# A change to a kernel

A Trainium2 kernel in raw Bass. Each change is traced through the code before it is run; then its result is given, and at the end why.

## The inputs

From the reference program:

~~~python
kernel_name = 'mk_gnn_preln_d2_gnn_r8_9d28d5'
~~~

The reference program's inputs, by name, type and shape:

~~~text
x: float32 [3125, 512]
src: int32 [50000]
dst: int32 [50000]
L0_gnn_Wq: float32 [512, 512]
L0_gnn_bq: float32 [512]
L0_gnn_Wk: float32 [512, 512]
L0_gnn_bk: float32 [512]
L0_gnn_Wo: float32 [512, 512]
L0_gnn_bo: float32 [512]
L1_gnn_W1: float32 [512, 512]
L1_gnn_b1: float32 [512]
L1_gnn_W2: float32 [512, 512]
L1_gnn_b2: float32 [512]
~~~

## The kernel

This version passes the check below. Parts that the changes do not touch are left out, as marked.

~~~python
def build(nc, io):
    import concourse.bass as bass
    from concourse import mybir
    from contextlib import ExitStack
    F32, F32R, BF16, F16, I32 = mybir.dt.float32, mybir.dt.float32r, mybir.dt.bfloat16, mybir.dt.float16, mybir.dt.int32
    ALU, ACT, AX = mybir.AluOpType, mybir.ActivationFunctionType, mybir.AxisListType
    N, D = io["x"].shape
    E = io["src"].shape[0]
    H = 8
    DH = D // H
    WIN = 125
    NW = N // WIN
# ... lines 13 to 15 left out
    CT = 17
# ... lines 17 to 35 left out
    with ctx:
# ... lines 37 to 48 left out
            arena = under_rows.enter_context(nc.sbuf_tensor("arena", [128, 2 * CT * D], F32))
# ... lines 50 to 166 left out
        turn = [wide[2][:, i * 512:(i + 1) * 512] for i in range(2)]
        sums = ctx.enter_context(nc.psum_tensor("sums", [128, 1024], F32))
        halves = sums[0:WIN, :].rearrange("p (u c) -> p u c", u=2)[:, :, 0:HD + HH]
        denp, accp = [halves[:, :, 0:HH], halves[:, :, HD:HD + HH]], [halves[:, :, HH:HH + HD], halves[:, :, 0:HD]]
        tiny = sums[:, 512 + HD + HH:1024]
        ends_T = turn[0][0:H, 0:256].rearrange("p (k n) -> p k n", k=2)
        carry = turn[0][:, 256:256 + 2 * H].rearrange("p (k h) -> p k h", k=2)
        whole_turn = turn[1][0:H, 0:256].rearrange("p (k n) -> p k n", k=2)
        alphap = turn[1][0:WIN, 256:256 + H]
        aggp = sums[0:WIN, 0:D]
        degp = turn[1][0:WIN, KC * WIN:KC * WIN + 1]
        copied = [wide[k][:, D:2 * D] for k in range(2)]
        late_iota = sums[:, 512:512 + WIN]
        totp = tiny[:, 0:2 * NW].rearrange("p (j w) -> p j w", j=2)
        table_rows = sums[0:1, 0:2 * len(KEPT) * GTAB]
        assert 2 * len(KEPT) * GTAB <= 512
        turned_keys = [sums[:, 0:COLS], sums[:, COLS:2 * COLS]]
        bias_parts = sem("bias_parts")
        XG = 5
        XT = NW // XG
        COUNTED = 5
        NORMS = [(0, 1), (1, 2), (2, XG)]
        ROOTS_AT, NORM_AT = {1: 1, 6: 2}, {3: 1, 8: 2}
        ROW_SPLIT = [(0, 112), (112, WIN)]
        x_in, w_in, bias_in, ends_in = [sem(f"x_in{n}") for n in range(XG)], sem("w_in"), sem("bias_in"), sem("ends_in")
        part_ready, rest_ready, attn_second = sem("part_ready"), sem("rest_ready"), sem("attn_second")
        consts = sem("consts")
        pool_step = sem("pool_step")
        step = sem("step")
        endf_ready, side_done, tot_ready, tot_free = sem("endf_ready"), sem("side_done"), sem("tot_ready"), sem("tot_free")
        sort_ready = sem("sort_ready")
        key_step = [sem("key_step0"), sem("key_step1")]
        keys_turned = [sem("keys_turned0"), sem("keys_turned1")]
        sorted_keys = [sem("sorted_keys0"), sem("sorted_keys1")]
        stored_keys = [sem("stored_keys0"), sem("stored_keys1")]
        sorted_nodes, stored_nodes = sem("sorted_nodes"), sem("stored_nodes")
        tabs_done = sem("tabs_done")
        var_ready, std_ready, norm_ready = sem("var_ready"), sem("std_ready"), sem("norm_ready")
        def node_sems(p, *more):
            return {n: sem(f"{p}_{n}") for n in ("turn_ready", "col_ready", "sum_ready", "out_ready", "out_free", "step", *more)}
        s1, s3, s5 = node_sems("qk", "turn_free", "row_ready", "k_ready"), node_sems("wo", "turn_free", "sum_free", "q_step"), node_sems("fin", "row_free", "sum_free")
        store1 = [sem("store1_0"), sem("store1_1")]
        STORE1 = 2 * 16 * len(ROW_SPLIT)
        GROUPS = [(0, 2), (2, 6), (8, 8), (16, 9)]
        ROW_PARTS = [(0, 112), (112, WIN)]
        assert GROUPS[2][0] <= NW - 2 and GROUPS[-1][0] + GROUPS[-1][1] == NW
        attn_in, ATTN_FROM = [part_ready, attn_second, rest_ready, bias_parts], [NW, 0, NW, 4]
        store4 = [sem("store4_0"), sem("store4_1")]
        h2_rstd, h2_shift, table_in = (sem(n) for n in ("h2_rstd", "h2_shift", "table_in"))
        load5 = [sem("load5_0"), sem("load5_1")]
        store5 = sem("store5")
        TABLES_AT = (NW - 6, 0)
        TURN_AT = {(NW - 5, 1): 0, (NW - 4, 1): 1, (NW - 2, 0): 2, (NW - 1, 1): 3}
        KEY_TURNS = [(238, 1), (251, 0), (271, 0), (286, 0)]
        PARTS = [(0, 3), (3, 4), (7, 5), (12, CT - 12)]
        head_made, tail_made = sem("head_made"), sem("tail_made")
        PART = [max(n for n, (t0, k) in enumerate(PARTS) if t0 <= t) for t in range(CT)]
        def chunk_sems(p):
            s = {n: sem(f"{p}_{n}") for n in ("idx_ready", "decode", "oh_ready", "step",
                                              "acc_ready", "out_free")}
            if p == "ag":
                s["pk_free"], s["acc_free"] = sem("ag_pk_free"), sem("ag_acc_free")
            ready = "den_ready" if p == "at" else "out_ready"
            s[ready] = sem(f"{p}_{ready}")
            s["pk_in"] = [sem(f"{p}_pk_in{b}") for b in range(2)]
            s["rows_in"] = [[sem(f"{p}_rows_in{b}_{n}") for n in range(len(PARTS))] for b in range(2)]
            s["rows_free"] = [sem(f"{p}_rows_free{n}") for n in range(len(PARTS))]
            last = "store" if p == "at" else "kept"
            s[last] = sem(f"{p}_{last}")
            return s
        at, ag = chunk_sems("at"), chunk_sems("ag")
        list_in = [sem("list_in0"), sem("list_in1")]
        q_in = [sem("q_in0"), sem("q_in1")]
        q_free = sem("q_free")
        hot_tail_ready = sem("hot_tail_ready")
        first_hot = sem("first_hot")
        ohT_ready, wide_free, q_ready = sem("ohT_ready"), sem("wide_free"), sem("q_ready")
        rows_scaled, merge_step, acc_scaled, tail_ready, act_tail_ready = (sem(n) for n in ("rows_scaled", "merge_step", "acc_scaled", "tail_ready", "act_tail_ready"))
        act_msg_ready, msg_ready, exp_ready, msgs_free = (sem(n) for n in ("act_msg_ready", "msg_ready", "exp_ready", "msgs_free"))
        flag_step, whole_turned, whole_kept = (sem(n) for n in ("flag_step", "whole_turned", "whole_kept"))
# ... lines 247 to 253 stand in the diff
        HOT_TAIL, SCALE_AT = 6, 13
        BO_AT = 6
        SEG = [0, 2, 1, 1, 1, 1, 1, 1, 6]
        MID_SEG = 1
        EARLY = 11
        assert len(SEG) == len(Q_GROUPS) and MT <= EARLY <= sum(SEG) and sum(SEG) + MID_SEG <= CT
        STEPS, FLAG_STEPS = 2 * len(Q_GROUPS) + 9, 5
        SEG_STEP, PASSED_STEP, RES_STEP, LINKED_STEP = STEPS - 7, STEPS - 4, STEPS - 1, FLAG_STEPS - 1
        passed = {n: sem(f"{n}_passed") for n in ("sp", "pool", "dve", "pe")}
        def hold(eng, name, signal, value):
            eng.wait_ge(signal, value)
            eng.sem_inc(passed[name], 1)
        def pairs(eng, n, body):
            for t in range(n):
                body(t, t % 2, t // 2)
        def ahead(eng, n, depth, first, body):
            for d in range(depth):
                first(d, d % 2, d // 2)
            def both(t, b, i):
                first(t + depth, (b + depth) % 2, i + (b + depth) // 2)
                body(t, b, i)
            pairs(eng, n - depth, both)
            for t in range(n - depth, n):
                body(t, t % 2, t // 2)
        def given(eng, condition, body):
            if condition is True:
                body()
            elif condition is not False:
                with eng.If(condition):
                    body()
        def within(g, count):
            return True if isinstance(g, int) and g < NW else g < count
        def rounds(eng, bound, pair):
            for i in range(SURE + 1):
                pair(i)
            with eng.If(bound > 2 * SURE + 2):
                with eng.Fori(0, GMAX // 2 - SURE - 1) as k:
                    pair(k + (SURE + 1))
        def chunks(eng, count, body):
            def pair(i):
                for b in range(2):
                    given(eng, within(i * 2 + b, count), lambda: body(i * 2 + b, b, i))
            rounds(eng, count, pair)
        def pipeline(eng, count, full, tail):
            def pair(i):
                for b in range(2):
                    g = i * 2 + b
                    sure = within(g, count)
                    given(eng, sure, lambda: full(g, b, i))
                    if sure is not True:
                        with eng.If(g == count):
                            tail(g, b, i)
            rounds(eng, count + 1, pair)
        def chunk_count(eng, j):
            return eng.value_load(chunk_i[0:1, j, 2, LAG:LAG + 1], min_val=NW, max_val=GMAX - 1)
        def chunk_count_after(eng, j):
            eng.wait_ge(sort_ready, j + 1)
            return chunk_count(eng, j)
        block = ctx.enter_context(nc.Block())
        @block.sync
        def _(sp):
            for k, n in enumerate(("bq", "bk")):
                sp.dma_start(bias[k][0:BR, :], io[n].partition_broadcast(BR)).then_inc(bias_in, 16)
            for b in range(2):
                sp.dma_start(ends[:, b, :], io["src" if b == 0 else "dst"].rearrange("(p i) -> p i", i=EI)).then_inc(ends_in, 16)
            def load_x_group(n):
                tab = io["x"].rearrange("(t p) d -> p t d", p=WIN)[:, n * XT:(n + 1) * XT, :]
                for p0, p1 in ROW_SPLIT:
                    sp.dma_start(x_sb[p0:p1, n * XT:(n + 1) * XT, :], tab[p0:p1, :, :]).then_inc(x_in[n], 16)
            load_x_group(0)
            for k, n in enumerate(("Wq", "Wk")):
                sp.dma_start(w_sb[:, k, :, :], io[n].rearrange("(c p) d -> p c d", p=128)).then_inc(w_in, 16)
            for n in range(1, XG):
                load_x_group(n)
            def stored_qk(t):
                hold(sp, "sp", store1[t % 2], (t // 2 + 1) * STORE1)
                sp.sem_inc(s1["out_free"], 1)
            def store_qk(t, b, i):
                hold(sp, "sp", s1["out_ready"], t + 1)
                for p0, p1 in ROW_SPLIT:
# ... lines 334 to 447 left out
        def _(gp):
# ... lines 449 to 468 left out
            def gather(s, tab, into, g, b, first=0, end=CT):
                if first == 0:
                    hold(gp, "pool", s["idx_ready"], g + 1)
                for t in range(first, end):
                    if t == PARTS[PART[t]][0]:
# ... lines 474 to 546 left out
        def _(act):
# ... lines 548 to 638 left out
            def one(g, b, i):
                weights(g, b)
                act.wait_ge(msgs_free, g + 1)
                messages(g, b, MT, 8, act_msg_ready)
                act.wait_ge(whole_turned, g + 1)
                act.activation(whole_T, whole_turn, ACT.Copy).then_inc(whole_kept, 1)
                act.wait_ge(act_msg_ready, g * (CT - MT) + 7 - MT)
                act.sem_inc(at["rows_free"][1], 1)
                messages(g, b, 8, EARLY, act_msg_ready)
                act.wait_ge(at["acc_ready"], g + 1)
                messages(g, b, EARLY, 13, act_msg_ready)
                act.wait_ge(act_msg_ready, g * (CT - MT) + 12 - MT)
                act.sem_inc(at["rows_free"][2], 1)
                turned_fade(g, b)
                messages(g, b, 13, CT, act_msg_ready)
                act.wait_ge(act_msg_ready, (g + 1) * (CT - MT))
# ... lines 655 to 680 left out
            def make_heads(n, g, b, i):
                t0, k, part = HEADED[n]
                act.wait_ge(ag["rows_in"][b][part], (i + 1) * PARTS[part][1] * 16)
# ... lines 684 to 700 left out
        def _(pe):
# ... lines 702 to 714 left out
            for n in range(len(PARTS)):
# ... lines 716 to 784 left out
            def add_messages(g, b, t, tail=False):
# ... lines 786 to 791 left out
                elif t >= MT:
                    pe.wait_ge(act_msg_ready, g * (CT - MT) + t - MT + 1)
# ... lines 794 to 873 left out
            def agg(g, b, i):
# ... lines 875 to 877 left out
                for n, (t0, k) in enumerate(PARTS):
# ... lines 879 to 886 left out
                    last.then_inc(ag["acc_ready"] if n == len(PARTS) - 1 else ag["rows_free"][n], 1)
# ... lines 888 to 891 left out
                pe.sem_inc(ag["rows_free"][len(PARTS) - 1], 1)
# ... lines 893 to 900 left out
        def _(dve):
# ... lines 902 to 1140 left out
            def flags(g, b, scanned=lambda: None):
                st = Steps(flag_step, g, FLAG_STEPS)
                here = loc[:, b, 1:CT + 1]
                st.mark(dve.tensor_tensor(same[:, b, :], loc[:, b, 1:CT + 2], loc[:, b, 0:CT + 1], ALU.is_equal))
                st.mark(dve.tensor_tensor(sides_pen[:, b, :, :], here.unsqueeze(1).to_broadcast([128, 2, CT]),
                                          here[:, ::CT - 1].unsqueeze(2).to_broadcast([128, 2, CT]), ALU.is_equal))
                st.seen(2)
                st.then(dve.tensor_tensor(sides_pen[:, b, :, :], sides_pen[:, b, :, :], same[:, b, ::CT].unsqueeze(2).to_broadcast([128, 2, CT]), ALU.mult))
                st.then(dve.tensor_scalar(linked[:, b, :], linked[:, b, :], 1.0, BIG, ALU.subtract, ALU.mult))
                assert st.n == LINKED_STEP
                scanned()
                st.then(dve.tensor_copy(pen[:, 0:SEGS].rearrange("p (h t) -> p h t", h=H)[:, :, 1:CT], same[:, b, 1:CT].unsqueeze(1).to_broadcast([128, H, CT - 1])))
                st.end()
            dve.wait_ge(consts, 2 + 8 + 1)
            firsts = [(res[:, :, :], 0.0), (kept_sums[0][:, :], 0.0), (fade[:, :], 0.0), (others[:, :, :], 0.0),
                      (scratch[:, 0:4 * SEGS], -BIG), (from_left[:, :, :], -BIG), (from_right, -BIG)]
            for b in range(2):
                dve.wait_ge(store1[b], STORE1 * ((NW + 1 - b) // 2))
            for v, value in firsts:
                dve.memset(v, value).then_inc(step, 1)
            steps[0] += len(firsts)
            dve.wait_ge(step, steps[0])
            dve.sem_inc(at["step"], STEPS)
            dve.sem_inc(others_ready, 1)
            dve.sem_inc(merge_step, MERGE)
            dve.sem_inc(alpha_ready, 1)
            dve.sem_inc(acc_scaled, 1)
            dve.sem_inc(at["oh_ready"], 1)
            count = chunk_count(dve, 0)
            decode(at, 0, 0, 0, 5, 4)
            flags(0, 0)
            def messages(g, b, groups, ready):
                dve.wait_ge(exp_ready, g + 1)
                for t0, k in groups:
                    for u in range(2):
                        weights = den_in[1 - b][:, t0:t0 + k, u, :].unsqueeze(3).to_broadcast([128, k, HH, DH])
                        out, k_rows = (v.rearrange("p t (h d) -> p t h d", h=HH) for v in (msgs[:, t0:t0 + k, u, :], rows[:, 1 - b, t0:t0 + k, u * HD:(u + 1) * HD]))
                        last = dve.tensor_tensor(out, k_rows, weights, ALU.mult)
                    last.then_inc(ready, 1)
            def in_halves(v):
                return v.rearrange("p (u c) -> p u c", u=2)
            def merge(r, b):
                st = Steps(merge_step, r, MERGE)
                dve.wait_ge(alpha_ready, r + 1)
                dve.wait_ge(acc_scaled, r + 1)
                st.then(dve.tensor_tensor(kept_den[b], kept_den[1 - b], alpha[:, b, :], ALU.mult))
                dve.wait_ge(at["acc_ready"], r + 1)
                st.mark(dve.tensor_tensor(in_halves(kept_den[b]), in_halves(kept_den[b]), denp[b], ALU.add))
                st.mark(dve.tensor_tensor(in_halves(kept_sums[b][:, 0:D]), in_halves(kept_sums[b][:, 0:D]), accp[b], ALU.add))
                st.end()
            def merge_former(g, b, i):
                if b == 0:
                    given(dve, i > 0, lambda: merge(g, 0))
                else:
                    merge(g, 1)
            def attend(g, b, i):
                st = Steps(at["step"], g + 1, STEPS)
                node_hot(g, b)
                seam = isinstance(g, int) and g == 0
                if seam:
                    row_ids(at, 1 - b, i + b, 5)
                else:
                    dve.wait_ge(at["oh_ready"], g + 1)
                    decode(at, g + 1, 1 - b, i + b, 5, 4)
                merge_former(g, b, i)
                dve.wait_ge(msgs_free, g + 1)
                messages(g, b, [(0, MT)], msg_ready)
                made, summed = [], []
                for n in range(len(Q_GROUPS) + 1):
                    if n < len(Q_GROUPS):
                        t0, k = Q_GROUPS[n]
                        dve.wait_ge(q_ready, g * len(Q_GROUPS) + n + 1)
                        for part, (first, tiles) in enumerate(PARTS):
                            if t0 <= first < t0 + k:
                                dve.wait_ge(at["rows_in"][b][part], (i + 1) * tiles * 16)
                        if n >= 3:
                            st.seen(summed[n - 3])
                        made.append(st.mark(dve.tensor_tensor(prod[:, n % 3, 0:k * D], wide[n % 2][:, 0:k * D],
                                                              rows[:, b, t0:t0 + k, :].rearrange("p t d -> p (t d)"), ALU.mult)))
                    if seam and n == SEAM_DECODE:
                        decode(at, g + 1, 1 - b, i + b, 5, 4, False)
                    if n == 1:
                        dve.wait_ge(msg_ready, g + 1)
                        dve.sem_inc(at["rows_free"][0], 1)
                    if n > 0:
                        t0, k = Q_GROUPS[n - 1]
                        st.seen(made[n - 1])
                        dve.sem_inc(wide_free, 1)
                        summed.append(st.mark(dve.tensor_reduce(sc[:, :, t0:t0 + k].rearrange("p h t -> p t h"),
                                                                prod[:, (n - 1) % 3, 0:k * D].rearrange("p (t h d) -> p t h d", t=k, h=H), AX.X, ALU.add)))
                st.seen(summed[-1])
                def line(v):
                    return v.rearrange("p h t -> p (h t)")
                st.then(dve.tensor_tensor_scan(line(seg_max), pen[:, 0:SEGS], line(sc), -BIG, ALU.add, ALU.max))
                seg_made = st.mark(dve.tensor_tensor_scan(line(over)[:, ::-1], pen[:, 1:SEGS + 1][:, ::-1], line(seg_max)[:, ::-1], -BIG, ALU.add, ALU.max))
                assert seg_made == SEG_STEP
                flags(g + 1, 1 - b, lambda: st.seen(seg_made))
                st.mark(dve.tensor_copy(from_left[:, b, 0:1], from_left[:, 1 - b, 128:129]))
                dve.wait_ge(whole_kept, g + 1)
                dve.wait_ge(ends_turned, g + 1)
                st.mark(dve.tensor_tensor_scan(from_left[:, b, 1:129], whole_T[:, 0, :], ends_T[:, 0, :], from_left[:, 1 - b, 128:129], ALU.add, ALU.max))
                st.mark(dve.tensor_tensor_scan(from_right[:, 0:128][:, ::-1], whole_T[:, 1, :][:, ::-1], ends_T[:, 1, :][:, ::-1], -BIG, ALU.add, ALU.max))
                assert st.n == PASSED_STEP
                dve.wait_ge(first_hot, g + 1)
                dve.scalar_tensor_tensor(others[0:1, b, :], oh[0:1, b, 0, :], 1.0, first_chunk[0:1, b, :].to_broadcast([1, WIN]),
                                         ALU.subtract, ALU.mult).then_inc(others_ready, 1)
                hot_tail(b)
                dve.wait_ge(carry_turned, g + 1)
                st.then(dve.tensor_tensor(carried, carry.unsqueeze(3).to_broadcast([128, 2, H, CT]),
                                          sides_pen[:, b, :, :].unsqueeze(2).to_broadcast([128, 2, H, CT]), ALU.add))
                st.then(dve.tensor_reduce(top, reached, AX.X, ALU.max))
                res_made = st.mark(dve.tensor_tensor(res[:, :, :], sc[:, :, :], top, ALU.subtract))
                assert res_made == RES_STEP
                dve.wait_ge(faded_ready, g + 1)
                st.mark(dve.tensor_tensor(fade[:, :], carried[0:1, 0, :, 0], top[0:1, :, 0], ALU.subtract))
                st.end()
            def hot_tail(b):
                t0, k = CT - HOT_TAIL, HOT_TAIL
                dve.tensor_tensor(oh[:, b, t0:CT, :], iota[:, 0:WIN].unsqueeze(1).to_broadcast([128, k, WIN]),
                                  loc[:, b, t0 + 1:CT + 1].unsqueeze(2).to_broadcast([128, k, WIN]), ALU.is_equal).then_inc(hot_tail_ready, 1)
            def attend_last(g, b, i):
                merge_former(g, b, i)
                dve.wait_ge(at["acc_ready"], g + 1)
                messages(g, b, [(t, 4) for t in range(0, TT, 4)], tail_ready)
                dve.wait_ge(at["oh_ready"], g + 1)
                for n in range(2):
                    decode(ag, n, n, 0)
                window_dens(0)
                merge(g + 1, 1 - b)
            def window_dens(n):
                t0, k = GROUPS[n]
                v = attn_rows[:, t0:t0 + k, D:D + H]
                dve.wait_ge(attn_in[n], ATTN_FROM[n] + 16 * len(ROW_PARTS))
                dve.tensor_scalar(v, v, 1e-30, None, ALU.max).then_inc(s1["step"], 1)
                dve.wait_ge(s1["step"], NW + n + 1)
                dve.reciprocal(v, v).then_inc(at["den_ready"], 1)
            pipeline(dve, count, attend, attend_last)
            count1 = chunk_count(dve, 1)
            def sum_hot(g, b):
                dve.wait_ge(ag["oh_ready"], g + 1)
                dve.tensor_reduce(oh_sum[:, b, :], late_oh[:, b, :, :].bitcast(F32).rearrange("p t n -> p n t"), AX.X, ALU.add).then_inc(ag["kept"], 1)
            window_dens(1)
            DENS_AT = {3: 2, 10: 3}
            dve.wait_ge(bias_in, 48)
            def with_bias(t, b):
                for n, (t0, k) in enumerate(GROUPS):
                    if t == t0:
                        dve.wait_ge(x_in[n], 2 * 16 * len(ROW_PARTS))
                xt = x_sb[:, t, :]
                dve.tensor_tensor(xt, xt, bo_rows[:, :], ALU.add).then_inc(s3["q_step"], 1)
            def wo_stats(t, b):
                xt = x_sb[:, t, :]
                dve.wait_ge(s3["q_step"], t + 1)
                dve.wait_ge(s3["sum_ready"], t + 1)
                dve.tensor_tensor(xt, wide[b][0:WIN, 0:D], xt, ALU.add).then_inc(s3["step"], 1)
                hold(dve, "dve", s3["step"], t * 4 + 1)
                dve.sem_inc(s3["sum_free"], 1)
                dve.bn_stats(stats[:, b, :], xt).then_inc(s3["step"], 1)
                hold(dve, "dve", s3["step"], t * 4 + 2)
                dve.bn_aggr(mv[:, b, :], stats[:, b, :]).then_inc(s3["step"], 1)
                dve.wait_ge(s3["step"], t * 4 + 3)
                dve.wait_ge(s3["out_free"], t + 1)
                dve.tensor_scalar(rstd[:, b:b + 1], mv[:, b, 1:2], EPS, None, ALU.add).then_inc(s3["step"], 1)
                dve.wait_ge(s3["step"], t * 4 + 4)
                dve.sem_inc(var_ready, 1)
            def wo_norm(t, b):
# ... lines 1307 to 1332 left out
            def agg(g, b, i):
                st = Steps(ag["step"], g, 5)
                keep = first_chunk[0:WIN, b, :]
                def next_ids():
                    dve.wait_ge(ag["rows_in"][b][len(PARTS) - 1], (i + 1) * PARTS[-1][1] * 16)
# ... lines 1338 to 1388 left out
~~~

## The check

Each version is built for the chip and then run in the instruction-level simulator with its race detector on. The run must end, and the outputs must be finite and agree with the reference within bounds. A version can fail by a data race, a semaphore race, a deadlock, NaN or inf, wrong values, a read of memory that it has not written, or a refusal by the build. The simulator fills memory that was never written with NaN and refuses most reads of bytes that still belong to an earlier tile.

## Change 1, to the kernel above

~~~diff
--- before.py
+++ after.py
@@ -247,7 +247,7 @@
         ends_turned, carry_turned = sem("ends_turned"), sem("carry_turned")
         faded_ready, others_ready, alpha_turned, alpha_ready = (sem(n) for n in ("faded_ready", "others_ready", "alpha_turned", "alpha_ready"))
         Q_GROUPS = [(t, min(2, CT - t)) for t in range(0, CT, 2)]
-        MT = 3
+        MT = 2
         MERGE = 3
         LEAD = 3
         TT, SEAM_DECODE = 12, 5
~~~

### Trace

1. The diff has one hunk. `MT` goes from 3 to 2, while `Q_GROUPS`, `MERGE`, `LEAD`, `TT`, `SEAM_DECODE`, `PARTS` and `SEG` stay. `MT` appears in DVE `messages(g, b, [(0, MT)], msg_ready)`, in ACT `messages(g, b, MT, 8, act_msg_ready)`, in the ACT waits on `act_msg_ready`, in PE `elif t >= MT`, and in the assert on `EARLY`. Buffers touched are `msgs`, `rows` and `den_in`. Semaphores are `msg_ready`, `act_msg_ready` and, through them, `rows_free`.

2. Assert: `MT <= EARLY <= sum(SEG) and sum(SEG) + MID_SEG <= CT`. `SEG` sums to 0+2+1+1+1+1+1+1+6 = 14, so 2 <= 11 <= 14 and 15 <= 17 hold. `len(SEG)` is 9, and `Q_GROUPS` for 17 tiles has 9 groups. The build passes here.

3. Do the ACT counts still fit? ACT now makes tiles 2..16, which is 15 per chunk, and `CT - MT` = 15. In chunk g=0, tiles 2..6 give 5 increments, and the wait `7 - MT` = 5 means tile 6 is complete. Tiles up to 11 give 10 increments, and `12 - MT` = 10 agrees. The final wait is 15. For g=4 the base is 60, tile 6 completes at 65, and the wait is 60+5. PE for tile 2 waits `g * 15 + 2 - 2 + 1` = 15g+1, which is the first ACT message. These counts agree, so no hang arises from them. The branch for t < MT is left out.

4. Is tile 2 of `msgs` safely written by ACT? `act.wait_ge(msgs_free, g + 1)` stands before `messages(g, b, MT, 8, ...)`, the same gate DVE uses. The new writer has the same guard, and PE's tile 2 read follows `act_msg_ready`. The inner ACT instructions are left out, but the tile range is an argument. The `msgs` side closes.

5. Who releases the source rows? `PARTS = [(0, 3), (3, 4), (7, 5), (12, 5)]`, so part 0 of `rows` is tiles 0, 1, 2. The messages in trip g read `rows[:, 1 - b, ...]`, the rows of chunk g-1. Gather for g+1 then refills that same buffer 1-b, part by part. Release of part 0 is DVE's: `dve.wait_ge(msg_ready, g + 1)` then `dve.sem_inc(at["rows_free"][0], 1)` at n == 1. Before the change DVE itself read tiles 0..2, so `msg_ready` covered all of part 0. Now `msg_ready` at g+1 says only that DVE finished tiles 0 and 1. ACT reads tile 2.

6. Does any wait order ACT's read of tile 2 before the release? ACT raises `rows_free[1]` after tile 6 and `rows_free[2]` after tile 11, and those free parts 1 and 2. No printed ACT increment goes to `rows_free[0]`. On the DVE path to n == 1 the waits are `msgs_free` g+1, `exp_ready` g+1, `q_ready` 9g+1 and 9g+2, `rows_in` for this chunk, and `msg_ready`. `exp_ready` comes from the weights step, which precedes ACT's messages, so it carries nothing about tile 2.

7. Could `q_ready` carry the order through PE? That would need PE to have waited for `act_msg_ready` 15g+1 before finishing q group 1. The PE lines are left out. `SEG` begins 0, 2, 1: read as message tiles per q group, only tiles 0 and 1 fall beside group 1, and tile 2 falls with group 2. Nothing printed places tile 2 ahead of 9g+2.

8. Middle trip g=4, b=0: DVE multiplies `rows[:, 1, 0:2]`, `msg_ready` reaches 5, and `rows_free[0]` rises. The Pool gather for chunk 5 may start its part 0 into `rows[:, 1, 0:3]`, as `if t == PARTS[PART[t]][0]` checks once at t=0 (its body is left out). ACT may still be reading `rows[:, 1, 2]`. The Pool gather's data and this ACT read have no order unless a semaphore gives one, so the read and the overwrite conflict. The earliest trips behave alike: at g=0 the gather for chunk 1 fills buffer 1 while ACT reads tile 2 there.

9. The last chunk goes through `attend_last`, whose DVE part uses `TT` = 12 and not `MT`. No further gather in the `at` loop refills the buffer at that point, so it adds nothing new. In the `ag` loop no use of `MT` is printed.

10. Weighing: counts and assert hold, and no hang or build refusal shows. The forecast fault is the unordered pair of ACT's tile 2 read of `rows[:, 1 - b]` and the Pool gather's write of part 0, released by DVE alone. The race detector should meet it in the first attention chunks, before any wrong value reaches an output. The remaining doubt is a hidden wait in the left-out PE or Pool lines.

Verdict before the run: it fails with a data race (chance of passing: 8 in 100).

### Result

The version failed with a data race.

~~~text
RaceCondition: Single-core race (core 0)
WRITE(arena) without proper synchronization with prior op READ(arena) which is Activation instruction #192, but this WRITE is only synchronized with Activation instructions through #190. The current op is SDMA packets on SWDGE queue 0 (qPoolDynamic) engines 0,1,2,3,4,5,6,7,8,9,10,11,12,13,14,15 (#23 on engine 0).
Prior Instruction I-9852 : ACT Activation wait:S[msgs_free]>=1 out=[dt.float32@nodes_set+1060:[[12800, 128], [1, 64]]] in=[dt.float32@arena_set+9728:[[17408, 128], [1, 64]], 0, dt.float32@nodes_set+1316:[[12800, 128], [1, 1]], 0] func=ActivationFunctionType.Copy 
Current Instruction I-5148 :  PL DMACopy out=[dt.float32@arena_set+9728:[[17408, 128], [1, 512]]] in=[dt.float32@ktab_set:[[512, 3125], [1, 512]], dt.int32@idx_set+19:[[34, 128], [1, 1]], R[Pool_last_index_5146]] queue=qPoolDynamic mode=Copy oob_is_err=True cce_op=AluOpType.bypass single_packet=False ant_dge_precooked=False  update:S[at_rows_in1_0]+=16
~~~

## Trying a fix

Steps 5, 6 and 8 found this fault: the WRITE, I-5148, is Pool's gather for `at_rows_in1_0`; the READ, I-9852, is ACT's #192, ordered only through #190. The release of part 0 must cover ACT's tile 2, and DVE raises it alone, so DVE must wait.

~~~diff
--- before.py
+++ after.py
@@ -1222,4 +1222,5 @@
                     if n == 1:
                         dve.wait_ge(msg_ready, g + 1)
+                        dve.wait_ge(act_msg_ready, g * (CT - MT) + PARTS[0][1] - MT)
                         dve.sem_inc(at["rows_free"][0], 1)
                     if n > 0:
~~~

The wait is for 15g + 1, the increment of ACT's tile 2, so `rows_free[0]` now follows every read of tiles 0 to 2. DVE has already passed `exp_ready` and `msgs_free` for this trip, and ACT's first message likely needs nothing later from DVE, so a cycle is unlikely. Later increments follow in ACT's order, as for PE's waits. Left-out ACT or PE lines that assume three DVE tiles remain the risk. Chance of passing: 88 in 100.

The patched version passed the check.

The run confirms that the added wait closes the reported pair and that no second fault shows; the patched version was not run on a chip. The patch cures the fault and keeps `MT = 2`. It adds an order: at `n == 1` DVE now waits for ACT's tile 2. ACT's `one` could raise `rows_free[0]` instead, if it waited there for `msg_ready` too; that form was not run. That ACT's first message needs nothing later from DVE was a guess at left-out lines, marked as likely.

## Why change 1 failed

The deciding rule, from the message and the code, is that a buffer part may be released only after all its readers finish. In the passing kernel `MT = 3` equals the size of part 0, so `msg_ready` covered every reader of it in the message step. The Trainium skill's page "Trainium Architecture — The Big Picture" calls unsynchronised concurrent access to one memory a real hazard, so the result could be wrong on a chip too: ACT could read new rows.

The trace in hindsight. The forecast was right, and by the right cause; steps 5 and 6 decided it and step 8 named the same pair at g=0. Step 6 is false in its list: "the waits are `msgs_free` g+1, `exp_ready` g+1, `q_ready` 9g+1 and 9g+2, `rows_in` for this chunk, and `msg_ready`". From g=1 DVE also waits `at["oh_ready"]`, and in `merge` waits `alpha_ready`, `acc_scaled` and `at["acc_ready"]`, each at g+1. DVE waits `at["acc_ready"]` g+1 in `merge` before it makes this trip's tiles 0 and 1, so that count cannot stand for the sum of this trip's messages, and at g=0 `merge` is skipped, so the finding stands. Steps 7 and 9 leaned on left-out PE and Pool lines. The failing run settles the doubt about a hidden wait: none orders this pair.

To carry over. When a split point moves work between engines, compare it with the boundaries of the buffer parts those engines read. Check that each part's release is ordered, directly or through other waits, after every engine's reads of any tile in it.
